# A change to a kernel

A Trainium2 kernel in Tile for eight cores. Each change is traced through the code before it is run; then its result is given, and at the end why.

## The inputs

From the reference program:

~~~python
kernel_name = 'mk_cond_seq_d1_seqx_r4_61c717'
~~~

The reference program's inputs, by name, type and shape, before any split over the cores:

~~~text
x: bfloat16 [128, 64, 256]
cond_2048: bfloat16 [128, 512]
mask_BxSx1_fk1: bfloat16 [128, 64, 1]
L0_cond_ln_w: bfloat16 [256]
L0_cond_ln_b: bfloat16 [256]
L0_cond_Wq: bfloat16 [256, 256]
L0_cond_bq: bfloat16 [256]
L0_cond_Wk: bfloat16 [256, 256]
L0_cond_bk: bfloat16 [256]
L0_cond_Wv: bfloat16 [256, 256]
L0_cond_bv: bfloat16 [256]
L0_cond_W_emb: bfloat16 [512, 512]
L0_cond_b_emb: bfloat16 [512]
L0_cond_ln2_w: bfloat16 [256]
L0_cond_ln2_b: bfloat16 [256]
L0_cond_W_out: bfloat16 [256, 256]
L0_cond_b_out: bfloat16 [256]
~~~

## The kernel

This version passes the check below.

~~~python
from concourse import mybir
from concourse.replica_groups import get_cc_xor_peer_info
F32 = mybir.dt.float32
BF16 = mybir.dt.bfloat16
ALU = mybir.AluOpType
ACT = mybir.ActivationFunctionType
AX = mybir.AxisListType
ENG = mybir.EngineType
NB = 16
S = 64
D = 256
NG = 4
NSEND = 8
EPS = 1e-5
LOW = 1e-25
TANH = (0, 1,)
ORDER = """
bn00 bn01 ag0 ep0 lnw pw0 WWk WWq:A ab2:P xh00:D xh01:D tr00 bn10 tr01 ab3:P brm bn11 xT0:A mk1 ag1 ep1 bn30
ca1 pw1 qm0 brc:A mk2 bn21 ca2 bqc:A mk3 vm0 ab1:P eq0 xh11:D xh10:D bn20 km0 xb0:P ca3 mk4 tr10 bn31 tr11 mk5
ag2 cb1 xT1:A mk6 ag3 ep2 ek0 mk7 vv0:D pw2 vm1 cb4 cb3 am0 cb5 vv1:A km1 xh31:P xh21:D rk0 xh20:D qm1 ek1 at0
dm0 xh30:D tr20 eq1 bd03:P bd02:D am1 bd01:D tr21 xb3:P bd00:D tr30 rk1 tr31 rd0 xT2:A ym0 at1 dm1 yn00 xT3:A
km2 bd12:P bd10:D yn01 sq00 bd11:P km3 bd13:D xb1:D xb2:P sq01 ym1 rd1 hf vm3 e20:A ng0 ek3 yn10 p20 yn11 sq10
vm2 vv3:D sq11 wh00 ek2 am3 e21:D qm3 wm00:D p21 vv2:A rk3 ng1 wh01 zm00 at3 qm2 wm01:P eq3 wh10 wh11 am2
bd30:P wm10:D or00 th00 wm11:D bd31:P dm3 eq2 rk2 zm10 u00 bd33:P or10 zm11 at2 bd32:P th10 om00 rd3 bd21:P
bd22:D dm2 u10 ym3 ov00:A bd20:P rd2 th11 om10 sd00 fl zm01 bd23:P ov10:A yn30 fp th01 sd10 ym2 fc:D yn31 sq30
or01 fb u01 sq31 yn20 om01 ng3 e23:A yn21 sq20 p23 ov01:D tabS0 u11 sd01 wh31 or11 wh30 om11 wm31:D wm30:P
ov11:D sq21 zm31 ng2 or31 sd11 u31 e22:A om31 p22 zm30 ov31:A or30 u30 sd31 wh21 om30 wh20 wm21:D wm20:P
ov30:D zm21 or21 sd30 u21 zm20 om21 or20 ov21:A u20 sd21 om20 ov20:A sd20
""".split()
def input_shard_spec():
    a = ("core_a", "core_b", "hbm")
    return {
        "x": (a, None, None),
        "cond_2048": (a, None),
        "mask_BxSx1_fk1": (a, None, None),
    }
def kernel(tc, ins, outs):
    nc = tc.nc
    with (
        tc.sbuf_pool(name="w", bufs=1) as wp,
        tc.psum_pool(name="mm", bufs=6) as pp,
        tc.psum_pool(name="pa", bufs=1) as pap,
    ):
        recvs = [wp.tile([128, 8, 2, D], BF16, name=f"recv{g}") for g in range(NG)]
        again = [wp.tile([128, 8, 2, D], BF16, name=f"again{g}") for g in range(NG)]
        flags = wp.tile([128, 8, 16], F32, name="flags")
        with tc.collective(
            replica_groups=[list(range(8))], shared_outs=[r[:] for r in [*recvs, *again, flags]], sems=8 + 3
        ) as cc:
            with tc.manual_schedule(engines={ENG.PE, ENG.Activation, ENG.DVE, ENG.Pool, ENG.SP}):
                kern = _Kernel(tc, nc, cc, ins, outs, wp, pp, pap, recvs, again, flags)
                kern.loads()
                for step in ORDER:
                    kern.emit(step)
                kern.guard()
_WHOLE = ("hf", "tabS0", "mk1", "mk2", "mk3", "mk4", "mk5", "mk6", "mk7", "ca1", "ca2", "ca3", "cb1", "cb3", "cb4", "cb5", "fl", "fp", "fc", "fb")
class _Kernel:
    def __init__(self, tc, nc, cc, ins, outs, wp, pp, pap, recvs, again, flags):
        self.tc, self.nc, self.cc, self.wp, self.pp, self.recvs = tc, nc, cc, wp, pp, recvs
        self.again, self.flags, self.nsent = again, flags, 0
        self.x, self.cond, self.mask = ins["x"][:], ins["cond_2048"][:], ins["mask_BxSx1_fk1"][:]
        self.P = {k[len("L0_cond_"):]: v[:] for k, v in ins.items() if k.startswith("L0_cond_")}
        self.out = outs[0][:]
        self.ap = pap.tile([128, 8, 128], F32, name="att")
        t, each = self.t, lambda shape, dt, name: [self.t(shape, dt, f"{name}{i}") for i in range(NG)]
        self.st = each([128, 2, 6], F32, "st")
        self.xh = each([128, 2, D], BF16, "xh")
        self.xT = each([128, 2, 256], BF16, "xT")
        self.ek = each([128, 2, D], BF16, "ek")
        self.eq = each([128, 2, 256], BF16, "eq")
        self.at = each([128, 2, 4, 32], BF16, "at")
        self.atbd = each([128, 8, 128], BF16, "atbd")
        self.y = each([128, 2, D], BF16, "y")
        self.ysum = each([128, 2], F32, "ysum")
        self.ngm = each([128, 2], F32, "ngm")
        self.ssq = each([128, 2], F32, "ssq")
        self.rs2 = each([128, 2], F32, "rs2")
        self.wh = each([128, 2, D], BF16, "wh")
        self.wm = each([128, 2, D], BF16, "wm")
        self.u = each([128, 2, 2, 128], BF16, "u")
        self.tz = each([128, 2, 2, 128], BF16, "tz")
        self.second = False
        self.ot = [r[:, 0] for r in recvs]
        self.xb = each([128, 2, D], BF16, "xb")
        self.mv = t([128, NG, 2, 2], F32, "mv")
        self.rs = t([128, NG, 2], F32, "rs")
        self.rec = t([128, NG, 24], F32, "rec")
        self.vt = t([128, 8, 8, 33], BF16, "vt")
        self.ps = {}
    def emit(self, step):
        nc, (name, _, eng) = self.nc, step.partition(":")
        op = name if name in _WHOLE else name.rstrip("0123456789")
        args = [int(d) for d in name[len(op):]]
        if eng:
            args.append({"A": nc.scalar, "D": nc.vector, "P": nc.gpsimd}[eng])
        a = self.nc.get_next_instruction_name()
        getattr(self, "op_" + op)(*args)
        self.__dict__.setdefault("_om", []).append(f"{name},{a},{self.nc.get_next_instruction_name()}"); (len(self._om) % 8 == 0) and (print("OPMAP", *self._om), self._om.clear())
    def psum(self, key, dt=F32):
        self.ps[key] = self.pp.tile([128, 512 if dt == F32 else 1024], dt, name="mm")
        return self.ps[key]
    def t(self, shape, dt, name):
        return self.wp.tile(shape, dt, name=name)
    def loads(self):
        nc, t, P = self.nc, self.t, self.P
        v, s, g, sy = nc.vector, nc.scalar, nc.gpsimd, nc.sync
        xv = self.x.rearrange("b n d -> (b n) d").rearrange("(g t p) d -> g p t d", g=NG, t=2)
        self.xall = t([128, NG, 2, D], BF16, "xall")
        self.wraw = t([128, 3, 2, D], BF16, "wraw")
        self.lnwb = t([128, 2, 2], BF16, "lnwb")
        self.wor = t([128, 2, D], BF16, "wor")
        self.wemb = t([128, 4, 512], BF16, "wemb")
        self.m8 = t([8, 128], BF16, "m8")
        self.rows = t([1, 2, D], BF16, "rows")
        self.cnd = t([NB, 512], BF16, "cnd")
        self.bembp = t([128, 512], BF16, "bembp")
        self.ln2 = t([64, 2, 128], BF16, "ln2")
        self.bout = t([128, D], BF16, "bout")
        wv = lambda nm: P[nm].rearrange("(c p) n -> p c n", c=2)
        g.dma_start(out=self.rows[:, 0, :], in_=P["bq"].unsqueeze(0))
        g.dma_start(out=self.rows[:, 1, :], in_=P["bv"].unsqueeze(0))
        sy.dma_start(out=self.xall[:, 0], in_=xv[0])
        s.dma_start(out=self.wraw[:, 0], in_=wv("Wk"))
        s.dma_start(out=self.lnwb[:, 0, :], in_=P["ln_w"].rearrange("(c p) -> p c", c=2))
        sy.dma_start(out=self.wraw[:, 1], in_=wv("Wq"))
        sy.dma_start(out=self.wraw[:, 2], in_=wv("Wv"))
        s.dma_start(out=self.lnwb[:, 1, :], in_=P["ln_b"].rearrange("(c p) -> p c", c=2))
        sy.dma_start(out=self.m8[:], in_=self.mask.rearrange("(t b) n o -> t (b n o)", b=2))
        sy.dma_start(out=self.xall[:, 1], in_=xv[1])
        sy.dma_start(out=self.cnd[:], in_=self.cond[:, :])
        for i in (2, 3):
            sy.dma_start(out=self.xall[:, i], in_=xv[i])
        sy.dma_start(out=self.wemb[:], in_=P["W_emb"].rearrange("(c p) n -> p c n", c=4))
        self.zero = t([128, 128], BF16, "zero")
        v.memset(self.zero[:], 0.0)
        self.ident = t([128, 128], BF16, "ident")
        g.memset(self.ident[:], 1.0)
        g.affine_select(out=self.ident[:], in_=self.ident[:], pattern=[[-1, 128]], compare_op=ALU.is_equal,
                        fill=0.0, base=0, channel_multiplier=1)
        self.half = t([128, 128], BF16, "half")
        wu = self.psum("warm")
        for _ in range(10):
            nc.tensor.matmul(wu[:].rearrange("p (r n) -> p r n", r=4), self.zero[:],
                             self.zero[:].unsqueeze(1).to_broadcast([128, 4, 128]), start=True, stop=True)
        s.activation(t([1, 2], BF16, "exp_table")[:], self.zero[0:1, 0:2], ACT.Exp)
        self.ones = t([128, 128], BF16, "ones")
        v.memset(self.ones[:], 1.0)
        self.twos = t([128, 32], BF16, "twos")
        v.memset(self.twos[:], 2.0)
        self.nhalf = t([128, 2], F32, "nhalf")
        v.memset(self.nhalf[:], -0.5)
        self.epsd = t([128, 1], F32, "epsd")
        v.memset(self.epsd[:], EPS * float(D) ** 3)
        self.hm = t([128, 4], BF16, "hm")
        v.memset(self.hm[:], 0.0)
        for h in range(4):
            v.memset(self.hm[32 * h : 32 * h + 32, h : h + 1], 1.0)
        self.brow = t([128, D], BF16, "brow")
        v.memset(self.brow[:], 0.0)
        self.scT = t([128, 4, 32], BF16, "scT")
        v.memset(self.scT[:], 0.0)
        v.memset(self.bembp[:], 0.0)
        v.memset(self.bembp[32:33, 0:D], 1.0)
        sy.dma_start(out=self.bembp[0:1, :], in_=P["b_emb"].unsqueeze(0))
        sy.dma_start(out=self.bout[:], in_=P["b_out"].partition_broadcast(128))
        sy.dma_start(out=self.wor[:], in_=wv("W_out"))
        for j in range(2):
            for h, nm in enumerate(("ln2_w", "ln2_b")):
                sy.dma_start(out=self.ln2[32 * j : 32 * j + 32, h, :],
                             in_=P[nm][128 * j : 128 * j + 128].partition_broadcast(32))
        self.Bz = t([128, 128], BF16, "Bz")
        v.memset(self.Bz[:], 0.0)
        v.memset(self.atbd[0][:], 0.0)
        self.lnw = t([128, 2], F32, "lnw")
        self.W = t([128, 3, 2, D], BF16, "W")
        self.Abc = t([128, 8, D], BF16, "Abc")
    def op_ab(self, i, e):
        e.memset(self.atbd[i][:], 0.0)
    def op_lnw(self):
        self.nc.vector.tensor_copy(self.lnw[:], self.lnwb[:, 0, :])
    def op_WWk(self):
        for c in range(2):
            self.nc.vector.tensor_scalar(self.W[:, 0, c], self.wraw[:, 0, c], self.lnw[:, c : c + 1], None, ALU.mult)
    def op_WWq(self, e):
        for c in range(2):
            o, i, w = self.W[:, 1:3, c], self.wraw[:, 1:3, c], self.lnw[:, c : c + 1]
            if e is self.nc.scalar:
                e.activation(o, i, ACT.Copy, scale=w)
            else:
                e.tensor_scalar(o, i, w, None, ALU.mult)
    def op_brm(self):
        pe, p, lnb, one = self.nc.tensor, self.psum("br"), self.lnwb[:, 1], self.ones[0:1, 0:1]
        for ci in range(2):
            pe.matmul(p[0:1, 0:D], lnb[:, ci : ci + 1], self.wraw[:, 2, ci, :], start=(ci == 0), stop=False)
        pe.matmul(p[0:1, 0:D], one, self.rows[:, 1, :], start=False, stop=True)
        for c in range(2):
            for ci in range(2):
                pe.matmul(p[:, D + c : D + c + 1], self.wraw[:, 1, ci, 128 * c : 128 * c + 128], lnb[:, ci : ci + 1],
                          start=(ci == 0), stop=False)
            pe.matmul(p[:, D + c : D + c + 1], self.rows[:, 0, 128 * c : 128 * c + 128], one, start=False, stop=True)
    def op_brc(self, e):
        (e.copy if e is self.nc.scalar else e.tensor_copy)(self.brow[0:1, :], self.ps["br"][0:1, 0:D])
    def op_bqc(self, e):
        self.bq = self.t([128, 2], F32, "bqc")
        (e.copy if e is self.nc.scalar else e.tensor_copy)(self.bq[:], self.ps["br"][:, D : D + 2])
    def op_mk1(self):
        self.mx = self.t([8, 2], F32, "mmax")
        self.m3 = self.m8[:].rearrange("t (b n) -> t b n", b=2)
        self.nc.vector.tensor_reduce(self.mx[:], self.m3, axis=AX.X, op=ALU.max)
    def op_mk2(self):
        self.md = self.t([8, 2, S], F32, "mdif")
        self.nc.vector.tensor_tensor(self.md[:], self.m3, self.mx[:].unsqueeze(2).to_broadcast([8, 2, S]), ALU.subtract)
    def op_mk3(self):
        self.mw = self.t([8, 2, 128], BF16, "mw")
        self.nc.scalar.activation(self.mw[:, 0, :], self.md[:].rearrange("t b n -> t (b n)"), ACT.Exp, scale=1e6)
    def op_mk4(self):
        self.nc.vector.tensor_tensor(self.mw[:, 1, :], self.mw[:, 0, :], self.m8[:], ALU.mult)
    def op_mk5(self):
        mp = self.psum("mk", BF16)
        for j in range(2):
            self.nc.tensor.transpose(mp[:, 8 * j : 8 * j + 8], self.mw[:, j, :], self.ident[0:8, 0:8])
    def op_mk6(self):
        self.mc = self.t([128, 2, 8], F32, "mc")
        self.nc.vector.tensor_copy(self.mc[:], self.ps["mk"][:, 0:16].rearrange("p (j t) -> p j t", j=2))
    def op_mk7(self):
        self.nc.vector.tensor_copy(self.vt[:, :, :, 32], self.mc[:, 0, :].unsqueeze(2).to_broadcast([128, 8, 8]))
    def op_ca1(self):
        self.cp = self.psum("ca", BF16)
        for c in range(4):
            self.nc.tensor.transpose(self.cp[:, NB * c : NB * c + NB], self.cnd[:, 128 * c : 128 * c + 128],
                                     self.ident[0:NB, 0:NB])
    def op_ca2(self):
        self.th = self.t([128, 4 * NB], BF16, "cth")
        self.nc.scalar.activation(self.th[:], self.cp[:, 0 : 4 * NB], ACT.Tanh, scale=0.5)
    def op_ca3(self):
        self.nc.vector.scalar_tensor_tensor(
            self.scT[:, :, 0:NB], self.th[:].rearrange("p (c b) -> p c b", c=4), 1.0,
            self.cp[:, 0 : 4 * NB].rearrange("p (c b) -> p c b", c=4), ALU.add, ALU.mult)
    def op_cb1(self):
        pe, ep = self.nc.tensor, self.psum("cb")
        for h in range(2):
            for c in range(5):
                for j in range(2):
                    w = slice(256 * h + 128 * j, 256 * h + 128 * j + 128)
                    pe.matmul(ep[32 * j : 32 * j + 32, 128 * h : 128 * h + 128],
                              self.scT[:, c, :] if c < 4 else self.twos[:],
                              self.wemb[:, c, w] if c < 4 else self.bembp[:, w],
                              start=(c == 0), stop=(c == 4), tile_position=(0, 32 * j))
    def op_cb3(self):
        A = self.t([64, 128], BF16, "A")
        self.nc.vector.scalar_tensor_tensor(A[:], self.ps["cb"][0:64, 0:128], 0.5 * float(D) ** 1.5,
                                            self.ln2[:, 0, :], ALU.mult, ALU.mult)
        sy = self.nc.sync
        ad = self.tc.dram_tile([NB, D], BF16, name="a_rows")
        for j in range(2):
            sy.dma_start(out=ad[:, 128 * j : 128 * j + 128], in_=A[32 * j : 32 * j + NB, :])
        av = ad[:, :].rearrange("(t b) d -> b t d", b=2)
        for b in range(2):
            sy.dma_start(out=self.Abc[64 * b : 64 * b + 64], in_=av[b].unsqueeze(0).to_broadcast([64, 8, D]))
    def op_cb4(self):
        self.t1 = self.t([64, 128], F32, "t1")
        self.nc.vector.scalar_tensor_tensor(self.t1[:], self.ps["cb"][0:64, 0:128], 0.5, self.ln2[:, 1, :],
                                            ALU.mult, ALU.mult)
    def op_cb5(self):
        self.nc.vector.scalar_tensor_tensor(self.Bz[0:64, :], self.ps["cb"][0:64, 128:256], 0.5, self.t1[:],
                                            ALU.mult, ALU.add)
    def op_bn(self, i, k):
        self.nc.vector.bn_stats(self.st[i][:, k, :], self.xall[:, i, k, :])
    def op_ag(self, i):
        for k in range(2):
            self.nc.vector.bn_aggr(self.mv[:, i, k, :], self.st[i][:, k, :])
    def op_ep(self, i):
        g = slice(i, i + 1 + (i == 2))
        self.nc.vector.tensor_scalar(self.rs[:, g], self.mv[:, g, :, 1], EPS, None, ALU.add)
    def op_pw(self, i):
        n = 1 + (i == 2)
        o = self.rs[:, i : i + n]
        self.nc.gpsimd.tensor_tensor(o, o, self.nhalf[:].unsqueeze(1).to_broadcast([128, n, 2]), ALU.pow)
    def op_xb(self, i, e):
        e.tensor_tensor(self.xb[i][:], self.xall[:, i], self.bout[:].unsqueeze(1).to_broadcast([128, 2, D]), ALU.add)
    def op_xh(self, i, k, e):
        e.tensor_scalar(self.xh[i][:, k, :], self.xall[:, i, k, :], self.mv[:, i, k, 0:1],
                                     self.rs[:, i, k : k + 1], ALU.subtract, ALU.mult)
    def op_tr(self, i, k):
        xtp = self.ps[f"xt{i}"] if k else self.psum(f"xt{i}", BF16)
        for c in range(2):
            self.nc.tensor.transpose(xtp[:, c * 256 + k * 128 : c * 256 + k * 128 + 128],
                                     self.xh[i][:, k, 128 * c : 128 * c + 128], self.ident[:])
    def op_xT(self, i, e):
        src = self.ps[f"xt{i}"][:, 0:512].rearrange("p (c n) -> p c n", c=2)
        (e.copy if e is self.nc.scalar else e.tensor_copy)(self.xT[i][:], src)
    def op_km(self, i, shift=None):
        pe, o, xT, W = self.nc.tensor, self.psum(f"k{i}"), self.xT[i], self.W
        for k in range(2):
            for c in range(2):
                pe.matmul(o[:, 256 * k : 256 * k + 256], xT[:, c, 128 * k : 128 * k + 128], W[:, 0, c, :],
                          start=(c == 0), stop=(c == 1 and shift is None))
            if shift is not None:
                pe.matmul(o[:, 256 * k : 256 * k + 256], self.sel4[:, 128 * k : 128 * k + 128], shift,
                          start=False, stop=True)
    def op_ek(self, i):
        self.nc.scalar.activation(self.ek[i][:], self.ps[f"k{i}"][:].rearrange("p (t d) -> p t d", t=2), ACT.Exp)
    def op_vm(self, i):
        pe, p, xT, W = self.nc.tensor, self.psum(f"v{i}"), self.xT[i], self.W
        for k in range(2):
            o = p[:, 256 * k : 256 * k + 256]
            for c in range(2):
                pe.matmul(o, xT[:, c, 128 * k : 128 * k + 128], W[:, 2, c, :], start=(c == 0), stop=False)
            pe.matmul(o, self.ones[:, 0:128], self.brow[:], start=False, stop=True)
    def op_vv(self, i, e):
        p, mc = self.ps[f"v{i}"], self.mc[:, 1, 2 * i : 2 * i + 2]
        if e is self.nc.vector:
            e.tensor_tensor(self.vt[:, 2 * i : 2 * i + 2, :, 0:32], p[:].rearrange("p (k h l) -> p k h l", k=2, h=8),
                            mc.unsqueeze(2).unsqueeze(3).to_broadcast([128, 2, 8, 32]), ALU.mult)
            return
        for k in range(2):
            e.activation(self.vt[:, 2 * i + k, :, 0:32],
                         p[:, 256 * k : 256 * k + 256].rearrange("p (h l) -> p h l", h=8),
                         ACT.Copy, scale=mc[:, k : k + 1])
    def op_qm(self, i, shift=None):
        pe, p, xT, W = self.nc.tensor, self.psum(f"q{i}"), self.xT[i], self.W
        for co in range(2):
            o = p[:, 256 * co : 256 * co + 256]
            for c in range(2):
                pe.matmul(o, W[:, 1, c, 128 * co : 128 * co + 128], xT[:, c, :],
                          start=(c == 0), stop=(c == 1 and shift is None))
            if shift is not None:
                pe.matmul(o, self.hsel[:, 128 * co : 128 * co + 128], shift, start=False, stop=True)
    def op_eq(self, i):
        for co in range(2):
            self.nc.scalar.activation(self.eq[i][:, co, :], self.ps[f"q{i}"][:, 256 * co : 256 * co + 256], ACT.Exp,
                                      bias=self.bq[:, co : co + 1])
    def op_am(self, i):
        for k in range(2):
            for h in range(8):
                c, r = h // 4, h % 4
                for b in range(2):
                    self.nc.tensor.matmul(
                        self.ap[32 * r : 32 * r + 32, 4 * b + 2 * k + c, 64 * (i % 2) : 64 * (i % 2) + 33],
                        self.ek[i][64 * b : 64 * b + 64, k, 32 * h : 32 * h + 32],
                        self.vt[64 * b : 64 * b + 64, 2 * i + k, h, :], start=True, stop=True,
                        tile_position=(64 * b, 32 * r))
    def op_dm(self, i):
        for k in range(2):
            for c in range(2):
                self.nc.tensor.matmul(self.ap[:, 2 * k + c, 64 * (i % 2) + 33 : 64 * (i % 2) + 37],
                                      self.eq[i][:, c, 128 * k : 128 * k + 128], self.hm[:], start=True, stop=True)
    def op_rk(self, i):
        self.nc.vector.reciprocal(self.rec[:, i, 0:8], self.ap[:, :, 64 * (i % 2) + 32])
    def op_at(self, i):
        self.nc.vector.scalar_tensor_tensor(
            self.at[i][:].rearrange("p b q e -> p (b q) e"),
            self.rec[:, i, 0:8].unsqueeze(2).to_broadcast([128, 8, 32]), 1e37,
            self.ap[:, :, 64 * (i % 2) : 64 * (i % 2) + 32], ALU.min, ALU.mult)
    def op_rd(self, i):
        o = 64 * (i % 2) + 33
        self.nc.vector.reciprocal(self.rec[:, i, 8:24].rearrange("p (q e) -> p q e", q=4), self.ap[:, 0:4, o : o + 4])
    def op_bd(self, i, r, e):
        (e.copy if e is self.nc.scalar else e.tensor_copy)(
            self.atbd[i][32 * r : 32 * r + 32, :, 32 * r : 32 * r + 32],
            self.at[i][32 * r : 32 * r + 32].rearrange("p b q e -> p (b q) e"))
    def op_ym(self, i):
        yp = self.psum(f"y{i}")
        for k in range(2):
            for c in range(2):
                for b in range(2):
                    self.nc.tensor.matmul(yp[64 * b : 64 * b + 64, 256 * k + 128 * c : 256 * k + 128 * c + 128],
                                          self.eq[i][:, c, 128 * k + 64 * b : 128 * k + 64 * b + 64],
                                          self.atbd[i][:, 4 * b + 2 * k + c, :], start=True, stop=True)
    def op_yn(self, i, k):
        self.nc.vector.scalar_tensor_tensor(
            self.y[i][:, k, :].rearrange("p (h l) -> p h l", h=8),
            self.ps[f"y{i}"][:, 256 * k : 256 * k + 256].rearrange("p (h l) -> p h l", h=8), 1.0,
            self.rec[:, i, 8 + 8 * k : 16 + 8 * k].unsqueeze(2).to_broadcast([128, 8, 32]),
            ALU.mult, ALU.mult, accum_out=self.ysum[i][:, k : k + 1])
    def op_sq(self, i, k):
        junk = self.t([128, D], BF16, f"junk{i}{k}")
        self.nc.scalar.activation(junk[:], self.y[i][:, k, :], ACT.Square, scale=-float(D),
                                  bias=self.ysum[i][:, k : k + 1], accum_out=self.ssq[i][:, k : k + 1])
    def op_ng(self, i):
        self.nc.vector.tensor_scalar(self.ngm[i][:], self.ysum[i][:], -1.0 / D, None, ALU.mult)
    def op_e(self, _, i, e):
        if e is self.nc.scalar:
            e.activation(self.rs2[i][:], self.ssq[i][:], ACT.Identity, bias=self.epsd[:])
        else:
            e.tensor_scalar(self.rs2[i][:], self.ssq[i][:], EPS * float(D) ** 3, None, ALU.add)
    def op_p(self, _, i):
        self.nc.gpsimd.tensor_tensor(self.rs2[i][:], self.rs2[i][:], self.nhalf[:], ALU.pow)
    def op_wh(self, i, k):
        self.nc.vector.tensor_scalar(self.wh[i][:, k, :], self.y[i][:, k, :], self.ngm[i][:, k : k + 1],
                                     self.rs2[i][:, k : k + 1], ALU.add, ALU.mult)
    def op_wm(self, i, k, e):
        e.tensor_tensor(self.wm[i][:, k, :], self.wh[i][:, k, :], self.Abc[:, 2 * i + k, :], ALU.mult)
    @staticmethod
    def _halves(ks):
        return (range(2), "") if not ks else (range(ks[0], ks[0] + 1), str(ks[0]))
    def op_zm(self, i, *ks):
        hs, tag = self._halves(ks)
        n = len(hs)
        zp = self.psum(f"z{i}{tag}")[:, 0 : 256 * n].rearrange("p (c k n) -> p c k n", c=2, k=n)
        ident = self.half if i in TANH and not self.second else self.ident
        j = 4 * i + 2 * hs[0]
        for c in range(2):
            b = 32 * c + j
            self.nc.tensor.matmul(zp[:, c].rearrange("p k (b n) -> p (k b) n", b=2), self.Bz[:],
                                  ident[:, b : b + 2 * n].unsqueeze(2).to_broadcast([128, 2 * n, S]),
                                  start=True, stop=False)
            for k in hs:
                self.nc.tensor.matmul(zp[:, c, k - hs[0]], self.wm[i][:, k, 128 * c : 128 * c + 128],
                                      ident[:], start=False, stop=(k == hs[-1]))
    def op_th(self, i, *ks):
        hs, tag = self._halves(ks)
        n = len(hs)
        self.nc.scalar.activation(self.tz[i][:, :, hs[0] : hs[0] + n, :],
                                  self.ps[f"z{i}{tag}"][:, 0 : 256 * n].rearrange("p (c k n) -> p c k n", c=2, k=n),
                                  ACT.Tanh)
    def op_hf(self):
        self.nc.vector.tensor_scalar(self.half[:], self.ident[:], 0.5, None, ALU.mult)
    def op_tabS0(self):
        self.nc.scalar.activation(self.t([1, 2], BF16, "silu_table")[:], self.zero[0:1, 0:2], ACT.Silu)
    def op_u(self, i, *ks):
        hs, tag = self._halves(ks)
        n = len(hs)
        zp = self.ps[f"z{i}{tag}"][:, 0 : 256 * n].rearrange("p (c k n) -> p c k n", c=2, k=n)
        u = self.u[i][:, :, hs[0] : hs[0] + n, :].rearrange("p c k n -> p c (k n)")
        zp = zp.rearrange("p c k n -> p c (k n)")
        if i in TANH and not self.second:
            tz = self.tz[i][:, :, hs[0] : hs[0] + n, :].rearrange("p c k n -> p c (k n)")
            self.nc.vector.scalar_tensor_tensor(u, tz, 1.0, zp, ALU.add, ALU.mult)
        else:
            self.nc.scalar.activation(u, zp, ACT.Silu)
    def op_or(self, i, *ks):
        hs, tag = self._halves(ks)
        n = len(hs)
        o = self.psum(f"o{i}{tag}")[:, 0 : 256 * n]
        self.nc.tensor.matmul(o, self.ident[:], self.xb[i][:, hs[0] : hs[0] + n, :], start=True, stop=False)
    def op_om(self, i, *ks):
        hs, tag = self._halves(ks)
        p = self.ps[f"o{i}{tag}"]
        for k in hs:
            o = p[:, 256 * (k - hs[0]) : 256 * (k - hs[0]) + 256]
            for c in range(2):
                self.nc.tensor.matmul(o, self.u[i][:, c, k, :], self.wor[:, c, :], start=False,
                                      stop=(c == 1 and k == hs[-1]))
    def op_ov(self, i, *ks):
        e = ks[-1]
        hs, tag = self._halves(ks[:-1])
        n = len(hs)
        (e.copy if e is self.nc.scalar else e.tensor_copy)(self.ot[i][:, hs[0] : hs[0] + n, :],
                            self.ps[f"o{i}{tag}"][:, 0 : 256 * n].rearrange("p (t d) -> p t d", t=n))
    def op_fl(self):
        v, r = self.nc.vector, self.rec[:].rearrange("p g e -> p (g e)")
        ok, self.okn = self.t([128, 24 * NG], BF16, "ok"), self.t([128, 1], BF16, "okn")
        v.tensor_scalar(ok[:], r, LOW, None, ALU.is_gt)
        v.scalar_tensor_tensor(ok[:], r, 1.0 / LOW, ok[:], ALU.is_lt, ALU.mult, accum_out=self.okn[:])
    def op_fp(self):
        self.nc.tensor.matmul(self.psum("fl")[:, 0:1], self.ones[:], self.okn[:], start=True, stop=True)
    def op_fc(self, e):
        self.flag = self.t([128, 16], F32, "flag")
        src = self.ps["fl"][:, 0:1].to_broadcast([128, 16])
        (e.copy if e is self.nc.scalar else e.tensor_copy)(self.flag[:], src)
    def op_fb(self):
        self.flag_inc = self.cc.remote_dma_broadcast_einops(
            self.flags[:], self.flag[:], remote_sem=self.cc.sems[-1], repeat="R p f -> S p R f")
    def guard(self):
        v, full = self.nc.vector, 128 * 24 * NG
        self.cc.wait_inc(self.cc.sems[-1], self.flag_inc, acquire=[self.flags[:]])
        low, count = self.t([1, 1], F32, "low"), self.t([1, 1], mybir.dt.int32, "count")
        v.tensor_reduce(low[:], self.flags[0:1, :, 0], axis=AX.X, op=ALU.min)
        v.tensor_copy(count[:], low[:])
        good = self.nc.values_load(count[0:1, 0:1], min_val=0, max_val=full)
        with self.tc.If(good < full):
            self.ot = [r[:, 0] for r in self.again]
            self.recvs, self.second = self.again, True
            self.safe_consts()
            for i in range(NG):
                self.safe(i)
                self.emit_all(i, "am dm rk at rd bd0:P bd1:P bd2:P bd3:P ym yn0 yn1 sq0 sq1 ng e2:D p2 wh0 wh1 wm0:P wm1:P "
                                 "zm u or om ov:A")
                self.op_sd(i)
    def emit_all(self, i, ops):
        for o in ops.split():
            name, _, eng = o.partition(":")
            n = 2 if name in ("e2", "p2") else len(name.rstrip("0123456789"))
            self.emit(f"{name[:n]}{i}{name[n:]}" + (f":{eng}" if eng else ""))
    def safe_consts(self):
        v, pe, t = self.nc.vector, self.nc.tensor, self.t
        self.sel4 = t([4, 256], BF16, "sel4")
        v.tensor_copy(self.sel4[:].rearrange("p (b n) -> p b n", b=4),
                      self.ident[0:4, 0:4].unsqueeze(2).to_broadcast([4, 4, S]))
        self.hsel = t([8, D], BF16, "hsel")
        v.tensor_copy(self.hsel[:].rearrange("p (h d) -> p h d", h=8),
                      self.ident[0:8, 0:8].unsqueeze(2).to_broadcast([8, 8, 32]))
        p = self.psum("bqr")
        for ci in range(2):
            pe.matmul(p[0:1, 0:D], self.lnwb[:, 1, ci : ci + 1], self.wraw[:, 1, ci, :], start=(ci == 0), stop=False)
        pe.matmul(p[0:1, 0:D], self.ones[0:1, 0:1], self.rows[:, 0, :], start=False, stop=True)
        self.bqr = t([1, D], BF16, "bqr")
        v.tensor_copy(self.bqr[:], p[0:1, 0:D])
    def safe(self, i):
        v, pe, t, xT, W = self.nc.vector, self.nc.tensor, self.t, self.xT[i], self.W
        p = self.psum(f"ks{i}")
        for co in range(2):
            for c in range(2):
                pe.matmul(p[:, 256 * co : 256 * co + 256], W[:, 0, c, 128 * co : 128 * co + 128], xT[:, c, :],
                          start=(c == 0), stop=(c == 1))
        mk = t([128, 2, 4], F32, f"mk{i}")
        v.tensor_reduce(mk[:], p[:].rearrange("p (c b n) -> p c b n", c=2, b=4), axis=AX.X, op=ALU.max)
        mkb = t([128, 2, 4], BF16, f"mkb{i}")
        v.tensor_scalar(mkb[:], mk[:], -1.0, None, ALU.mult)
        tp = self.psum(f"kt{i}", BF16)
        for c in range(2):
            pe.transpose(tp[0:4, 128 * c : 128 * c + 128], mkb[:, c, :], self.ident[:])
        shk = t([4, D], BF16, f"shk{i}")
        v.tensor_copy(shk[:], tp[0:4, 0:D])
        self.op_km(i, shk[:])
        self.op_ek(i)
        p = self.psum(f"qs{i}")
        for k in range(2):
            o = p[:, 256 * k : 256 * k + 256]
            for c in range(2):
                pe.matmul(o, xT[:, c, 128 * k : 128 * k + 128], W[:, 1, c, :], start=(c == 0), stop=False)
            pe.matmul(o, self.ones[0:1, :], self.bqr[:], start=False, stop=True)
        mq = t([128, 16], F32, f"mq{i}")
        v.tensor_reduce(mq[:], p[:].rearrange("p (h d) -> p h d", d=32), axis=AX.X, op=ALU.max)
        mqb = t([128, 2, 8], BF16, f"mqb{i}")
        v.tensor_scalar(mqb[:].rearrange("p k h -> p (k h)"), mq[:], -1.0, None, ALU.mult)
        tp = self.psum(f"qt{i}", BF16)
        for k in range(2):
            pe.transpose(tp[0:8, 128 * k : 128 * k + 128], mqb[:, k, :], self.ident[:])
        shq = t([8, 256], BF16, f"shq{i}")
        v.tensor_copy(shq[:], tp[0:8, 0:256])
        self.op_qm(i, shq[:])
        self.op_eq(i)
    def op_sd(self, i, *ks):
        tc, cc, sy, recv = self.tc, self.cc, self.nc.sync, self.recvs[i]
        hs, tag = self._halves(ks)
        n, k0 = len(hs), hs[0]
        ot = self.ot[i][:, k0 : k0 + n, :]
        ov = self.out.rearrange("b n d -> (b n) d").rearrange("(r g t p) d -> g t p r d", r=8, g=NG, t=2)[i]
        sem, done, first = cc.sems[-3 if self.second else self.nsent], cc.sems[-2], self.nsent == 0
        self.nsent += 1
        last = self.nsent == NSEND or (self.second and i == NG - 1)
        for arm in tc.SwitchCoreId([ENG.Pool, ENG.SP], n=128):
            rank = arm.logical % 8
            if rank:
                p = get_cc_xor_peer_info(arm.logical, rank, node_id_4=arm.node_id_4)
                cc.remote_dma(recv[:, rank, k0 : k0 + n, :], ot, remote_sem=sem, local_sem=done, pid=p.peer_pid,
                              routing_id=p.peer_routing_id, dma_engine_mask=p.peer_dma_mask)
                if last:
                    cc.wait_inc(done, (NG if self.second else NSEND) * bin(p.peer_dma_mask).count("1"),
                                acquire_for_writing=self.ot, block_collective=True)
            else:
                total = sum(
                    bin(get_cc_xor_peer_info(arm.logical + r, r, node_id_4=arm.node_id_4).peer_dma_mask).count("1")
                    for r in range(1, 8)
                )
                if first:
                    cc.wait_entry_barrier(synchronizes=[r[:] for r in [*self.recvs, *self.again]])
                cc.wait_inc(sem, total, acquire=[recv[:, 1:8, k0 : k0 + n, :]])
                for k in hs:
                    sy.dma_start(out=ov[k], in_=recv[:, :, k])
~~~

## The check

Each version is built for the chip and then run in the instruction-level simulator with its race detector on. The run must end, and the outputs must be finite and agree with the reference within bounds. A version can fail by a data race, a semaphore race, a deadlock, NaN or inf, wrong values, a read of memory that it has not written, or a refusal by the build. The simulator fills memory that was never written with NaN and refuses most reads of bytes that still belong to an earlier tile. Tile gives a tile its slot at its first write; tiles of one tag take their slots in the order in which the code first writes them, while other ready work may be reordered; a deadlock over slots is found when the kernel is built.

## Change 1, to the kernel above

~~~diff
--- before.py
+++ after.py
@@ -15,17 +15,16 @@
 LOW = 1e-25
 TANH = (0, 1,)
 ORDER = """
-bn00 bn01 ag0 ep0 lnw pw0 WWk WWq:A ab2:P xh00:D xh01:D tr00 bn10 tr01 ab3:P brm bn11 xT0:A mk1 ag1 ep1 bn30
-ca1 pw1 qm0 brc:A mk2 bn21 ca2 bqc:A mk3 vm0 ab1:P eq0 xh11:D xh10:D bn20 km0 xb0:P ca3 mk4 tr10 bn31 tr11 mk5
-ag2 cb1 xT1:A mk6 ag3 ep2 ek0 mk7 vv0:D pw2 vm1 cb4 cb3 am0 cb5 vv1:A km1 xh31:P xh21:D rk0 xh20:D qm1 ek1 at0
-dm0 xh30:D tr20 eq1 bd03:P bd02:D am1 bd01:D tr21 xb3:P bd00:D tr30 rk1 tr31 rd0 xT2:A ym0 at1 dm1 yn00 xT3:A
-km2 bd12:P bd10:D yn01 sq00 bd11:P km3 bd13:D xb1:D xb2:P sq01 ym1 rd1 hf vm3 e20:A ng0 ek3 yn10 p20 yn11 sq10
-vm2 vv3:D sq11 wh00 ek2 am3 e21:D qm3 wm00:D p21 vv2:A rk3 ng1 wh01 zm00 at3 qm2 wm01:P eq3 wh10 wh11 am2
-bd30:P wm10:D or00 th00 wm11:D bd31:P dm3 eq2 rk2 zm10 u00 bd33:P or10 zm11 at2 bd32:P th10 om00 rd3 bd21:P
-bd22:D dm2 u10 ym3 ov00:A bd20:P rd2 th11 om10 sd00 fl zm01 bd23:P ov10:A yn30 fp th01 sd10 ym2 fc:D yn31 sq30
-or01 fb u01 sq31 yn20 om01 ng3 e23:A yn21 sq20 p23 ov01:D tabS0 u11 sd01 wh31 or11 wh30 om11 wm31:D wm30:P
-ov11:D sq21 zm31 ng2 or31 sd11 u31 e22:A om31 p22 zm30 ov31:A or30 u30 sd31 wh21 om30 wh20 wm21:D wm20:P
-ov30:D zm21 or21 sd30 u21 zm20 om21 or20 ov21:A u20 sd21 om20 ov20:A sd20
+bn00 bn01 ag0 lnw ep0 WWk pw0 WWq:A xh00:D xh01:D tr00 bn11 tr01 brm mk1 xT0:A bn10 ag1 mk2 ca1 ep1 bn21 km0
+pw1 ca2 mk3 bqc:D hf ca3 brc:A qm0 bn20 ek0 xh11:D vm0 xb2:P xh10:D eq0 mk4 ag2 bn31 tr10 tr11 mk5 bn30 cb1
+xT1:A ag3 mk6 ep2 mk7 vv0:A vm1 pw2 cb3 cb4 cb5 km1 vv1:A xh21:P xh20:D am0 xh30:D qm1 ek1 rk0 at0 dm0 tr20
+eq1 xb1:P xh31:D am1 rd0 tr21 ym0 rk1 xT2:A at1 tr30 tr31 dm1 yn00 xb0:P ym1 rd1 km2 sq00 yn01 yn10 vm2 sq01
+ng0 xT3:D ek2 yn11 qm2 e20:D sq10 vv2:D p20 km3 eq2 ng1 wm00 am2 dg01:P vm3 wm01 ek3 dg00:P rk2 wm11 sq11 zm01
+at2 zm00 vv3:D e21:A th01 qm3 p21 th00 u01 dm2 ym2 u00 eq3 dg11:P or01 rd2 om01 wm10 dg10:P am3 yn20 ov01:A
+dm3 or00 rk3 om00 rd3 sd01 sq20 zm11 fl zm10 ov00:A yn21 th11 fp sd00 th10 fc:D at3 or11 sq21 fb u11 ym3 tabS0
+e22:D om11 ng2 yn30 p22 or10 ov11:D u10 sd11 sq30 yn31 om10 dg20:P wm20 sq31 ov10:D zm20 dg21:A wm21 or20 sd10
+u20 ng3 zm21 wm31 e23:A om20 p23 xb3:D u21 or21 wm30 ov20:A om21 sd20 dg30:A dg31:A ov21:A zm31 sd21 zm30 u31
+or31 or30 u30 om31 om30 ov31:D ov30:D sd31 sd30
 """.split()
 def input_shard_spec():
     a = ("core_a", "core_b", "hbm")
@@ -69,13 +68,12 @@
         self.ek = each([128, 2, D], BF16, "ek")
         self.eq = each([128, 2, 256], BF16, "eq")
         self.at = each([128, 2, 4, 32], BF16, "at")
-        self.atbd = each([128, 8, 128], BF16, "atbd")
         self.y = each([128, 2, D], BF16, "y")
         self.ysum = each([128, 2], F32, "ysum")
         self.ngm = each([128, 2], F32, "ngm")
         self.ssq = each([128, 2], F32, "ssq")
         self.rs2 = each([128, 2], F32, "rs2")
-        self.wh = each([128, 2, D], BF16, "wh")
+        self.dg = each([128, 2, 128], BF16, "dg")
         self.wm = each([128, 2, D], BF16, "wm")
         self.u = each([128, 2, 2, 128], BF16, "u")
         self.tz = each([128, 2, 2, 128], BF16, "tz")
@@ -170,12 +168,9 @@
                              in_=P[nm][128 * j : 128 * j + 128].partition_broadcast(32))
         self.Bz = t([128, 128], BF16, "Bz")
         v.memset(self.Bz[:], 0.0)
-        v.memset(self.atbd[0][:], 0.0)
         self.lnw = t([128, 2], F32, "lnw")
         self.W = t([128, 3, 2, D], BF16, "W")
         self.Abc = t([128, 8, D], BF16, "Abc")
-    def op_ab(self, i, e):
-        e.memset(self.atbd[i][:], 0.0)
     def op_lnw(self):
         self.nc.vector.tensor_copy(self.lnw[:], self.lnwb[:, 0, :])
     def op_WWk(self):
@@ -355,18 +350,17 @@
     def op_rd(self, i):
         o = 64 * (i % 2) + 33
         self.nc.vector.reciprocal(self.rec[:, i, 8:24].rearrange("p (q e) -> p q e", q=4), self.ap[:, 0:4, o : o + 4])
-    def op_bd(self, i, r, e):
-        (e.copy if e is self.nc.scalar else e.tensor_copy)(
-            self.atbd[i][32 * r : 32 * r + 32, :, 32 * r : 32 * r + 32],
-            self.at[i][32 * r : 32 * r + 32].rearrange("p b q e -> p (b q) e"))
     def op_ym(self, i):
         yp = self.psum(f"y{i}")
         for k in range(2):
             for c in range(2):
-                for b in range(2):
-                    self.nc.tensor.matmul(yp[64 * b : 64 * b + 64, 256 * k + 128 * c : 256 * k + 128 * c + 128],
-                                          self.eq[i][:, c, 128 * k + 64 * b : 128 * k + 64 * b + 64],
-                                          self.atbd[i][:, 4 * b + 2 * k + c, :], start=True, stop=True)
+                for r in range(4):
+                    for b in range(2):
+                        n = 256 * k + 128 * c + 32 * r
+                        self.nc.tensor.matmul(yp[64 * b : 64 * b + 64, n : n + 32],
+                                              self.eq[i][32 * r : 32 * r + 32, c, 128 * k + 64 * b : 128 * k + 64 * b + 64],
+                                              self.at[i][32 * r : 32 * r + 32, b, 2 * k + c, :], start=True, stop=True,
+                                              tile_position=(32 * r, 64 * b))
     def op_yn(self, i, k):
         self.nc.vector.scalar_tensor_tensor(
             self.y[i][:, k, :].rearrange("p (h l) -> p h l", h=8),
@@ -386,11 +380,17 @@
             e.tensor_scalar(self.rs2[i][:], self.ssq[i][:], EPS * float(D) ** 3, None, ALU.add)
     def op_p(self, _, i):
         self.nc.gpsimd.tensor_tensor(self.rs2[i][:], self.rs2[i][:], self.nhalf[:], ALU.pow)
-    def op_wh(self, i, k):
-        self.nc.vector.tensor_scalar(self.wh[i][:, k, :], self.y[i][:, k, :], self.ngm[i][:, k : k + 1],
-                                     self.rs2[i][:, k : k + 1], ALU.add, ALU.mult)
-    def op_wm(self, i, k, e):
-        e.tensor_tensor(self.wm[i][:, k, :], self.wh[i][:, k, :], self.Abc[:, 2 * i + k, :], ALU.mult)
+    def op_wm(self, i, k):
+        self.nc.vector.scalar_tensor_tensor(self.wm[i][:, k, :], self.y[i][:, k, :], self.ngm[i][:, k : k + 1],
+                                            self.Abc[:, 2 * i + k, :], ALU.add, ALU.mult)
+    def op_dg(self, i, k, e):
+        o, d, w = self.dg[i][:, k, :], self.unit(i)[:], self.rs2[i][:, k : k + 1]
+        if e is self.nc.scalar:
+            e.activation(o, d, ACT.Copy, scale=w)
+        else:
+            e.tensor_scalar(o, d, w, None, ALU.mult)
+    def unit(self, i):
+        return self.half if i in TANH and not self.second else self.ident
     @staticmethod
     def _halves(ks):
         return (range(2), "") if not ks else (range(ks[0], ks[0] + 1), str(ks[0]))
@@ -398,16 +398,15 @@
         hs, tag = self._halves(ks)
         n = len(hs)
         zp = self.psum(f"z{i}{tag}")[:, 0 : 256 * n].rearrange("p (c k n) -> p c k n", c=2, k=n)
-        ident = self.half if i in TANH and not self.second else self.ident
         j = 4 * i + 2 * hs[0]
         for c in range(2):
             b = 32 * c + j
             self.nc.tensor.matmul(zp[:, c].rearrange("p k (b n) -> p (k b) n", b=2), self.Bz[:],
-                                  ident[:, b : b + 2 * n].unsqueeze(2).to_broadcast([128, 2 * n, S]),
+                                  self.unit(i)[:, b : b + 2 * n].unsqueeze(2).to_broadcast([128, 2 * n, S]),
                                   start=True, stop=False)
             for k in hs:
                 self.nc.tensor.matmul(zp[:, c, k - hs[0]], self.wm[i][:, k, 128 * c : 128 * c + 128],
-                                      ident[:], start=False, stop=(k == hs[-1]))
+                                      self.dg[i][:, k, :], start=False, stop=(k == hs[-1]))
     def op_th(self, i, *ks):
         hs, tag = self._halves(ks)
         n = len(hs)
@@ -475,7 +474,7 @@
             self.safe_consts()
             for i in range(NG):
                 self.safe(i)
-                self.emit_all(i, "am dm rk at rd bd0:P bd1:P bd2:P bd3:P ym yn0 yn1 sq0 sq1 ng e2:D p2 wh0 wh1 wm0:P wm1:P "
+                self.emit_all(i, "am dm rk at rd ym yn0 yn1 sq0 sq1 ng e2:D p2 wm0 wm1 dg0:D dg1:D "
                                  "zm u or om ov:A")
                 self.op_sd(i)
     def emit_all(self, i, ops):
~~~

### Trace

1. Hunks in order.
- ORDER is replaced: `ab`, `bd` and `wh` steps vanish, `dg` steps appear, and engine letters and sequence move.
- Tiles `atbd` and `wh` go; `dg` ([128, 2, 128] BF16 per group) arrives.
- The `atbd[0]` memset and `op_ab` go.
- `op_bd` goes, and `op_ym` becomes 32 matmuls with K=32, M=64, N=32 and `tile_position=(32 * r, 64 * b)` into the `y{i}` PSUM tile (tag `mm`).
- `op_wh` goes, `op_wm` becomes one fused DVE op, and `op_dg` and `unit` are new.
- `op_zm` takes `dg` as moving operand.
- The fallback string in `guard` is edited to match.

2. Do the new names have producers emitted first? `dg01:P` reads `self.half`, `rs2[0]`. `hf` stands early, after `bqc:D`. `e20:D` follows `sq00` and `sq01`; `p20` follows `e20`; `dg01` comes after `p20`. Middle trip: `sq11`, `sq10`, `e21:A`, `p21`, `dg11:P`, `dg10:P`, `zm11`, `zm10`. Last: `sq30`, `sq31`, `e23:A`, `p23`, `dg30:A`, `dg31:A`, `zm31`, `zm30`. `wm` reads `ngm` (`ng0` before `wm00`, `ng1` before `wm11`, `ng2` before `wm20`, `ng3` before `wm31`) and `Abc` (loaded by `cb3`, far earlier). Every read has its writer.

3. Other moved steps. `tr10` precedes `tr11`, so the `xt1` tile exists when k=1 looks it up. `ag1` follows `bn11` and `bn10`; `ep2` follows `ag2` and `ag3`; `pw2` precedes `xh21` and `xh31`. `brc` precedes `vm0`; `bqc` precedes `eq0`; `mk7` precedes `am0`. `xb0`, `xb1`, `xb2` and `xb3` each precede their `or`. `fl` follows `rk3` and `rd3`, so all of `rec` is written. `ap` halves are reused by i%2: `am2` follows `rk0` and `at0`, `dm2` follows `rd0`; `am3` follows `rk1`, `at1` and `rd1`. These hold.

4. Can the six `mm` slots deadlock? First writes run: warm, xt0, br, ca, k0, q0, v0, xt1, mk, cb, v1, k1, q1, xt2, y0, xt3, y1, k2, v2, q2, k3, v3, z01, z00, q3, y2, o01, o00, z11, z10, fl, o11, y3, o10, z20, o20, z21, o21, z31, z30, o31, o30. The seventh, v0, can take warm's slot, which has no reader. v0's reader `vv0:A` is emitted before `qm1`. y0's readers `yn00` and `yn01` precede `km3`. y1's readers `yn10` and `yn11` precede `zm01`. k3's reader `ek3` precedes `or01`. y2's last reader `yn21` precedes `or11`. o01's reader `ov01` precedes `ym3`. fl's reader `fc` precedes `zm21`. y3's last reader `yn31` precedes `zm31`. o20's reader `ov20:A` precedes `or30`. No cycle.

5. Arithmetic of the new `zm`. `wm` is (y − mean)·A, and `dg` is diag(rs2)·unit, so `wm.T @ dg` gives A·(y − mean)·rs2, halved for groups 0 and 1. The Bz term uses the same `unit`. `rs2` rounded to BF16 adds about 2^-9 relative error, of the order of the existing roundings. The A factor D^1.5 = 4096 and rs2 near 1/4096 stay well inside BF16 range.

6. Operands of `op_dg` and `op_wm`. Pool `tensor_scalar` with an SBUF [128, 1] scalar has SBUF operands only; no PSUM is touched. `wm` reads `y` and `Abc`, both starting at partition 0, so the two DVE inputs share a quadrant. Legal.

7. Indices of `op_ym`. For k=0, c=0, r=0: b=0 writes yp[0:64, 0:32], b=1 writes yp[64:128, 0:32]. Next r=1: b=0 writes yp[0:64, 32:64]. For k=1, c=0, r=2: columns 320 to 351. Last, k=1, c=1, r=3, b=1: n = 256+128+96 = 480, yp[64:128, 480:512]. The contraction takes eq rows 32r to 32r+31 and at[32r.., b, 2k+c], the same block that the removed block-diagonal held at index 4b+2k+c. Values are right if each write lands. Row position 32r agrees with both operands' start partition and column position 64b with the output's.

8. Which banks do these matmuls write? `psum` makes a [128, 512] F32 tile: 2048 bytes per partition, exactly one bank. So all 32 matmuls of one `ym` share one bank. Matmul 0 (r=0, b=0) uses row tile 0 and partitions 0–63; matmul 2 (r=1, b=0) uses row tile 32 and the same partitions 0–63, same bank, other columns. Does anything hold matmul 2 until matmul 0 has finished writing?

9. Between them stands only matmul 1, on row tile 0 and column tile 64. All are on the PE queue; no other engine produces anything between them, and no wait is written. PE order alone would close this, since the Trainium skill's TensorE page says matmuls start and complete in order. But that page also has matmuls in different row groups run concurrently, starting about 4 ns apart. Its PSUM page is explicit: different row tiles cannot access one PSUM bank at the same time, software must synchronise them, and two such writes into one bank × quadrant raise a collision, measured as error 1004 at four or more fp32 columns per matmul. Here each matmul writes 32 columns. Disjoint columns do not excuse it.

10. Would Tile insert the ordering? Its same-bank serialisation covers pairs of two engines; two TensorE instructions get queue order only, stated not to suffice across row tiles. So nothing closes the pair.

11. Is the pattern elsewhere in the printed code a counterexample? `op_am` uses row tiles 0 and 64, but `ap` index `4*b + 2*k + c` puts b=0 in entries 0–3 (bytes 0–2047) and b=1 in entries 4–7 (the next bank), so row tiles never share a bank there. `cb1` keeps row tile 0. The one-row bias matmuls in `brm` sit in row tile 0, whose rows the K=128 matmuls also occupy, so they are not disjoint row tiles. The new `op_ym` is the first place with disjoint row tiles in one bank.

12. Remaining places. Eight `sd` steps still number 0 to 7, with `sd01` first taking the entry barrier; each `ov` precedes its `sd`. The fallback string parses: `dg0:D` becomes `dg{i}0:D`, `wm0` becomes `wm{i}0`. Its `ym` carries the same bank sharing.

13. Weighing: dataflow, slots, semaphores and numbers close. The one open fault is `op_ym`, where four row tiles write one bank × quadrant with only queue order, first met at `ym0`. A bank conflict reported as a data race is the forecast; the residual doubt is whether the detector treats these closely issued PE writes as overlapping.

Verdict before the run: it fails with a data race (chance of passing: 20 in 100).

### Result

The version failed with a data race.

~~~text
concourse.bass_interp.WorkerRaceCondition: Worker process crashed during simulation: 1 (exit code 1), 2 (exit code 1), 3 (exit code 1), 4 (exit code 1), 5 (exit code 1), 6 (exit code 1), 7 (exit code 1), 8 (exit code 1)
Worker 1 raised bass_rust.PsumBankConflict: PSUM bank conflict (core 0): PE WRITE(mm_650) and the earlier PE WRITE(mm_650) both use PSUM bank 0, partitions 0-31, and nothing orders them: the earlier instruction is PE instruction #308 and engine PE is only synchronized with PE instructions through #218. PSUM collision: two Tensor Engine matmuls from different row tiles (stationary operands at SBUF partitions 0 and 32, tiling mode 32x64) write the same PSUM bank quadrant (partitions 0-63 and 0-63) without ordering. The PE array runs different row tiles of one tiling mode concurrently; on trn2 th [cut]
Prior Instruction I-651 :  PE Matmult out=[dt.float32@mm_650_set:[[512, 64], [1, 32]]] in=[dt.bfloat16@at0_138_set:[[256, 32], [1, 32]], dt.bfloat16@eq0_134_set:[[512, 32], [1, 64]]] start_tensor_calc=True stop_tensor_calc=True tile_size=(32, 64) tile_position=(0, 0) ldweights=False  layer=timed_kernel
Current Instruction I-653 :  PE Matmult out=[dt.float32@mm_650_set+32:[[512, 64], [1, 32]]] in=[dt.bfloat16@at0_138_set+8192:[[256, 32], [1, 32]], dt.bfloat16@eq0_134_set+16384:[[512, 32], [1, 64]]] start_tensor_calc=True stop_tensor_calc=True tile_size=(32, 64) tile_position=(32, 0) ldweights=False  layer=timed_kernel
Prior Instruction Traceback:
File "kernel.py", line 53, in kernel
kern.emit(step)
File "kernel.py", line 95, in emit
getattr(self, "op_" + op)(*args)
File "kernel.py", line 360, in op_ym
self.nc.tensor.matmul(yp[64 * b : 64 * b + 64, n : n + 32],
~~~

## Trying a fix

Steps 8 to 10 found it: `mm_650` is the `ym` tile, I-651 row tile 0, I-653 row tile 32, one bank, partitions 0-63. All eight banks are taken, so `op_at` masks with `hm` and `op_ym` contracts all 128 rows again, without `bd` copies. Step 11 clears other places.

~~~diff
--- before.py
+++ after.py
@@ -68,5 +68,6 @@
         self.ek = each([128, 2, D], BF16, "ek")
         self.eq = each([128, 2, 256], BF16, "eq")
-        self.at = each([128, 2, 4, 32], BF16, "at")
+        self.at = each([128, 8, 4, 32], BF16, "at")
+        self.rm = each([128, 8, 4], F32, "rm")
         self.y = each([128, 2, D], BF16, "y")
         self.ysum = each([128, 2], F32, "ysum")
@@ -345,7 +346,9 @@
     def op_at(self, i):
         self.nc.vector.scalar_tensor_tensor(
-            self.at[i][:].rearrange("p b q e -> p (b q) e"),
-            self.rec[:, i, 0:8].unsqueeze(2).to_broadcast([128, 8, 32]), 1e37,
-            self.ap[:, :, 64 * (i % 2) : 64 * (i % 2) + 32], ALU.min, ALU.mult)
+            self.rm[i][:], self.rec[:, i, 0:8].unsqueeze(2).to_broadcast([128, 8, 4]), 1e37,
+            self.hm[:].unsqueeze(1).to_broadcast([128, 8, 4]), ALU.min, ALU.mult)
+        self.nc.vector.tensor_tensor(
+            self.at[i][:], self.rm[i][:].unsqueeze(3).to_broadcast([128, 8, 4, 32]),
+            self.ap[:, :, 64 * (i % 2) : 64 * (i % 2) + 32].unsqueeze(2).to_broadcast([128, 8, 4, 32]), ALU.mult)
     def op_rd(self, i):
         o = 64 * (i % 2) + 33
@@ -355,11 +358,9 @@
         for k in range(2):
             for c in range(2):
-                for r in range(4):
-                    for b in range(2):
-                        n = 256 * k + 128 * c + 32 * r
-                        self.nc.tensor.matmul(yp[64 * b : 64 * b + 64, n : n + 32],
-                                              self.eq[i][32 * r : 32 * r + 32, c, 128 * k + 64 * b : 128 * k + 64 * b + 64],
-                                              self.at[i][32 * r : 32 * r + 32, b, 2 * k + c, :], start=True, stop=True,
-                                              tile_position=(32 * r, 64 * b))
+                for b in range(2):
+                    self.nc.tensor.matmul(yp[64 * b : 64 * b + 64, 256 * k + 128 * c : 256 * k + 128 * c + 128],
+                                          self.eq[i][:, c, 128 * k + 64 * b : 128 * k + 64 * b + 64],
+                                          self.at[i][:, 4 * b + 2 * k + c].rearrange("p r e -> p (r e)"),
+                                          start=True, stop=True)
     def op_yn(self, i, k):
         self.nc.vector.scalar_tensor_tensor(
~~~

Every `ym` matmul now spans all four row groups, as in the passing kernel, so no disjoint row tiles share its bank. The one-hot `hm` leaves exact zeros off the diagonal and the clamped reciprocal keeps them finite. `at` and `rm` add 1664 bytes per partition and group, less than the removed `atbd` and `wh` took beside `dg`. The broadcast views, and a later fault in the new ORDER or `dg` path that the collision hid, are the remaining risks. Chance of passing: 85 in 100.

The patched version passed the check.

The run confirms that the masked `at` passes the check; nothing was run on a chip. The patch cures the fault: no row tiles remain in `op_ym`, including the fallback's. It gives up the K=32 split; `op_at` writes 1024 elements per partition in place of 256, after one small op. The forecast's "exact zeros off the diagonal" holds only where `ap` is finite: zero times inf is NaN. The rest of the change stays.

## Why change 1 failed

The deciding rule is the PSUM page's in the Trainium skill: different row tiles may not access one bank at once, and software must order them. Tile gives two TensorE instructions queue order only.

Before the change, each `ym` matmul contracted all 128 rows of `eq` against the block-diagonal `atbd`, so `op_ym` used no separate row tiles.

A chip would be harmed: that page has error 1004 for such writes at four or more fp32 columns, and these have 32.

The trace in hindsight. Steps 8 to 10 decided it, and the message bears them out. One false detail: step 2's "`sq11`, `sq10`, `e21:A`" is given as emission order, but ORDER emits `sq10` before `sq11`; both still precede `e21:A`, so its conclusion holds. The result settles step 13's doubt: the detector does report these two PE writes, because nothing orders them. The patched version keeps the new ORDER, the fused `op_wm` and the `dg` path and passes, so no second fault stood behind the first in this check.

To carry over. When a change splits a matmul's contraction into row tiles by `tile_position`, check which PSUM bank and partitions each row tile writes: disjoint columns and PE queue order do not keep two row tiles of one tiling mode apart in one bank quadrant.
